# A change to a kernel

A Trainium2 kernel in raw Bass. Each change is traced through the code before it is run; then its result is given, and at the end why.

## The inputs

From the reference program:

~~~python
kernel_name = 'mk_cond_resid_d4_seqx_r2_3b558b'
~~~

The reference program's inputs, by name, type and shape:

~~~text
x: float32 [32, 128, 512]
itok_B_0_2: int32 [32]
itok_B_0_6: int32 [32]
condB_zX: float32 [32]
condB_zY: float32 [32]
condB_zR: float32 [32]
itok_B_0_7: int32 [32]
L0_cond_W1: float32 [512, 128]
L0_cond_b1: float32 [128]
L0_cond_v: float32 [128]
L1_cond_down_w: float32 [8, 512, 128]
L1_cond_down_b: float32 [8, 128]
L1_cond_up_w: float32 [8, 128, 512]
L1_cond_up_b: float32 [8, 512]
L1_cond_ln_g: float32 [8, 512]
L1_cond_ln_b: float32 [8, 512]
L3_cond_W1: float32 [512, 2048]
L3_cond_b1: float32 [2048]
L3_cond_W2: float32 [2048, 384]
L3_cond_b2: float32 [384]
L3_cond_We: float32 [8, 2048, 128]
L3_cond_be: float32 [8, 128]
~~~

## The kernel

This version passes the check below. Parts that the changes do not touch are left out, as marked.

~~~python
from contextlib import ExitStack
import concourse.bass as bass
from concourse import mybir
F32 = mybir.dt.float32
F32R = mybir.dt.float32r
I32 = mybir.dt.int32
BF16 = mybir.dt.bfloat16
ALU = mybir.AluOpType
ACT = mybir.ActivationFunctionType
AX = mybir.AxisListType
P = 128
NSEQ = 32
D = 512
DC = D // P
NPAIR = NSEQ // 2
TOK = 2 * P
HID = 2048
HC = HID // P
SH = 384
EX = 128
NPROF = 8
NEXP = 8
NEG = -1e30
# ... lines 24 to 38 stand in the diff
        def psum(name, shape):
            return ctx.enter_context(nc.psum_tensor(name, shape, F32))
        def sem(name):
            return ctx.enter_context(nc.semaphore(name))
        w1_hi = sb("w1_hi", [P, HC, DC, P], F32R)
# ... lines 44 to 65 stand in the diff
        ub_sb = sb("ub_sb", [P, D])
        lng_sb = sb("lng_sb", [P, D])
        lnb_sb = sb("lnb_sb", [P, D])
# ... lines 69 to 91 stand in the diff
        cnt = sb("cnt", [P, NSEQ])
        rows = sb("rows", [P, 2])
        half = sb("half", [P, 1])
# ... lines 95 to 97 left out
        rden = sb("rden", [P, 2])
# ... lines 99 to 104 stand in the diff
        sc = psum("sc", [P, 2, TOK])
        small = psum("small", [P, 4, P])
        turn = psum("turn", [P, DC, P])
        wide = psum("wide", [P, D])
# ... lines 109 to 115 stand in the diff
        w_in = [sem("w_in0"), sem("w_in1")]
        e_in = [sem(f"e_in{i}") for i in range(ESLOTS)]
        w1_hi_made, w1_lo_made = sem("w1_hi_made"), sem("w1_lo_made")
        w2_hi_made, w2_lo_made = sem("w2_hi_made"), sem("w2_lo_made")
        e_hi_made, e_lo_made = sem("e_hi_made"), sem("e_lo_made")
        xT_in, x_in = sem("xT_in"), sem("x_in")
        dw_in, uw_in = sem("dw_in"), sem("uw_in")
        ub_in, lnb_in, lng_in = sem("ub_in"), sem("lnb_in"), sem("lng_in")
        be_in = sem("be_in")
# ... lines 125 to 138 stand in the diff
        h_done, gelu_made = sem("h_done"), sem("gelu_made")
# ... lines 140 to 146 stand in the diff
            def index(row, k):
                return nc.sync.value_load(idx[0:1, row, bass.ds(k, 1)], min_val=0, max_val=7)
            def load_xT(s):
# ... lines 150 to 164 stand in the diff
            def load_biases(e, k):
                need(sp, xb_made, 2 * k)
                sp.dma_start(ub_sb[:, :], every(ub, e)).then_inc(ub_in, 16)
                sp.dma_start(lnb_sb[:, :], every(lnb, e)).then_inc(lnb_in, 16)
            def load_gain(e, k):
                need(sp, scaled_made, k)
                sp.dma_start(lng_sb[:, :], every(lng, e)).then_inc(lng_in, 16)
            def load_expert_bias(es, p):
                need(sp, res_made, 4 * p)
                for j in range(2):
                    sp.dma_start(be_sb[:, j, :], every(be, es[j])).then_inc(be_in, 16)
            def load_weights(w, es):
# ... lines 177 to 183 stand in the diff
                sp.dma_start(st[:, W1C + EX:W1C + EX + SH], w2[rows_, :]).then_inc(w_in[w % 2], 16)
                for j in range(2):
                    at = W1C + j * (EX + SH)
                    sp.dma_start(st[:, at:at + EX],
                                 we[bass.ds(es[j], 1), rows_, :].rearrange("a p n -> p (a n)")).then_inc(w_in[w % 2], 16)
            def load_experts(p, c, es):
                slot = c % ESLOTS
                if isinstance(p, int) and p == 1 and c < ESLOTS:
                    sp.wait_ge(w1_lo_made, HC)
                    sp.wait_ge(w2_lo_made, HC)
                else:
                    sp.wait_ge(e_lo_made, EPER * (p - 1) + c - ESLOTS + 1)
                for j in range(2):
                    sp.dma_start(estage[:, slot, :, j, :],
                                 we[bass.ds(es[j], 1), 2 * c * P:2 * (c + 1) * P, :].rearrange(
                                     "a (h p) n -> p (a h) n", p=P)).then_inc(e_in[slot], 16)
            def store(p):
                for j in range(2):
                    sp.wait_ge(sum_made, 4 * p + 2 * j + 2)
                    sp.dma_start(out[bass.ds(2 * p + j, 1)].rearrange("a p n -> p (a n)"), res[:, j, :]).then_inc(stored, 16)
            def step(p, front, mlp):
                s = p + 1
                more = front and not (isinstance(s, int) and s == NPAIR - 1)
                if mlp:
                    es = [index(1, 2 * p + j) for j in range(2)]
                if mlp and front:
                    es_next = [index(1, 2 * s + j) for j in range(2)]
                if front:
# ... lines 212 to 275 stand in the diff
            with nc.sync.Fori(1, NPAIR - 2) as p:
# ... lines 277 to 280 left out
            sp.wait_ge(stored, 16 * NSEQ)
        @block.gpsimd
        def _(pool):
            def fill(tile, value):
                pool.memset(tile, value).then_inc(masks_made, 1)
# ... lines 286 to 292 stand in the diff
                pool.affine_select(out=tile, in_=tile, compare_op=op, fill=value, base=base,
                                   pattern=[[step_f, n]], channel_multiplier=step_p).then_inc(masks_made, 1)
# ... lines 295 to 341 stand in the diff
                step(p, True, True)
            step(NPAIR - 1, False, True)
        @block.scalar
# ... lines 345 to 351 stand in the diff
                act.wait_ge(e_in[c % ESLOTS], 64 * (p - 1) + 32 * (c // ESLOTS) + 32)
                act.wait_ge(out_done, HC * (p - 1) + 2 * c + 2)
                act.copy(experts_of(w2e_hi, c), estage[:, c % ESLOTS, :, :, :]).then_inc(e_hi_made, 1)
            def step(p, front, mlp):
                s = p + 1
                first = isinstance(p, int) and p == 0
                for t in range(HC):
                    if mlp:
                        n = HC * p + t
                        act.wait_ge(h_done, n + 1)
                        act.activation(h_slot(t), h_slot(t), ACT.Gelu, bias=b1_sb[:, t:t + 1]).then_inc(gelu_made, 1)
# ... lines 363 to 369 stand in the diff
                        for j in range(2):
                            act.activation(prob[:, j, :], prob[:, j, :], ACT.Exp, bias=nmax[:, j:j + 1],
# ... lines 372 to 395 stand in the diff
                        c = t // 2 + 1
                        if c < EPER and not first:
                            split_experts_hi(p, c)
                        if c == EPER and front:
                            split_experts_hi(p + 1, 0)
# ... lines 401 to 408 stand in the diff
                step(p, True, True)
            step(NPAIR - 1, False, True)
        @block.vector
        def _(dve):
            made = [0]
            def table(ins):
                made[0] += 1
# ... lines 416 to 430 stand in the diff
                table(dve.tensor_scalar(nzr[:, :], cnt[:, :], 0.0, None, ALU.is_equal))
                table(dve.tensor_scalar(qb[:, :], cnt[:, :], 1.0, None, ALU.is_equal))
                table(dve.tensor_tensor(cnt[:, :], nzr[:, :], qb[:, :], ALU.add))
# ... lines 434 to 450 stand in the diff
                                  experts_of(w2e_hi, c).bitcast(F32), ALU.subtract).then_inc(e_lo_made, 1)
            def add_residual(p):
                dve.wait_ge(out_done, HC * (p + 1))
                need(dve, res_made, 4 * (p + 1))
                for j, cols, at in ((0, slice(0, SH), EX), (0, slice(SH, D), 0), (1, slice(0, SH), 0), (1, slice(SH, D), SH)):
                    dve.tensor_tensor(res[:, j, cols], acc[j][:, at:at + cols.stop - cols.start], res[:, j, cols],
                                      ALU.add).then_inc(sum_made, 1)
            def step(p, front, mlp):
                s = p + 1
                first = isinstance(p, int) and p == 0
                for t in range(HC):
# ... lines 462 to 475 left out
                    if mlp:
# ... lines 477 to 482 left out
                        dve.tensor_tensor(h_lo[:, t % 2, :], h_slot(t), h_hi[:, t % 2, :].bitcast(F32),
                                          ALU.subtract).then_inc(h_lo_made, 1)
                    if front and t == 1:
                        need(dve, sc_done, s + 1)
                        need(dve, pen_made, 6 * (s + 1))
                        dve.tensor_tensor(prob[:, :, :], sc[:, 1, :].rearrange("p (j n) -> p j n", j=2), prob[:, :, :],
                                          ALU.add).then_inc(ms_made, 1)
                        need(dve, ms_made, s + 1)
# ... lines 491 to 496 stand in the diff
                        need(dve, den_made, s + 1)
# ... lines 498 to 545 stand in the diff
                        c = t // 2 + 1
                        if c < EPER and not first:
# ... lines 548 to 550 left out
                for j in range(2 if front else 0):
                    need(dve, x3T_hi_made, 2 * s + j + 1)
# ... lines 553 to 558 stand in the diff
                step(p, True, True)
# ... lines 560 to 562 left out
        def _(pe):
            def mlp_in(p, t):
                n = HC * p + t
                if isinstance(p, int) and p == 0:
                    pe.wait_ge(w1_lo_made, t + 1)
# ... lines 568 to 575 left out
            def mlp_out(p, t):
# ... lines 577 to 584 left out
                for j in range(2):
                    cols = slice(j * P, j * P + D)
# ... lines 587 to 590 left out
            def transposes(dst, src, done):
# ... lines 592 to 597 stand in the diff
                    need(pe, th_made, s)
                    for c in range(DC):
                        last = pe.matmul(sc[:, 0, :], l0_w1_sb[:, c, :], xT_v[:, c, :], start=(c == 0), stop=(c == DC - 1))
                    last.then_inc(hid_done, 1)
# ... lines 602 to 653 stand in the diff
                    if mlp and t == 0 and not (isinstance(p, int) and p == 0):
                        mlp_out(p - 1, HC - 1)
# ... lines 656 to 659 left out
                    if front and t == HC - 1:
                        for j in range(2):
                            need(pe, x3_made, 2 * s + j + 1)
                            if j == 0:
                                need(pe, x1T_made, 2 * s + 2)
# ... lines 665 to 673 stand in the diff
                step(p, True, True)
# ... lines 675 to 680 stand in the diff
    import numpy as np
    import concourse.bacc as bacc
    from concourse.bass_utils import run_bass_kernel_spmd as run
    def row(name):
        return np.ascontiguousarray(inputs[name]).reshape(1, -1)
    def same(name):
        return np.ascontiguousarray(inputs[name])
    x = same("x")
    arrays = {
# ... lines 690 to 702 stand in the diff
# ... lines 703 to 709 left out
~~~

## The check

Each version is built for the chip and then run in the instruction-level simulator with its race detector on. The run must end, and the outputs must be finite and agree with the reference within bounds. A version can fail by a data race, a semaphore race, a deadlock, NaN or inf, wrong values, a read of memory that it has not written, or a refusal by the build. The simulator fills memory that was never written with NaN and refuses most reads of bytes that still belong to an earlier tile. The race detector takes semaphore waits and drains, with what follows from them, as order. Queue order serves between TensorE's matmuls and transposes, except in the row-tile case below; on another engine it does not order a compute instruction's write after an earlier compute instruction's read, whatever the distance. It also counts as data races, when nothing orders them, two engines on one PSUM bank and 32-partition quadrant, reads included; two matmuls from different row tiles of one tiling mode into one bank and quadrant; and two Pool instructions in which different Q7 cores both read or both write the same 16 partitions, the cores being counted from each operand's start partition. A wait on an engine's compute instruction covers its earlier compute instructions. Most reads of SBUF or PSUM bytes last written under another tensor's name are refused, padding included.

## Change 1, to the kernel above

~~~diff
--- before.py
+++ after.py
@@ -24,15 +24,18 @@
 EPS = 1e-5
 W1C = DC * P
 W2C = EX + SH + EX
-ESLOTS = 4
+ESLOTS = 2
 EPER = HC // 2
-WEIGHTS_EARLY = 8
+WEIGHTS_EARLY = 13
+T_PT, T_POOL, T_TURN, T_DOWN, T_UP, T_LAP = (3, 5), (4, 6), (5, 7), (6, 8), (7, 9), (10, 12)
+T_NORM, T_X2 = (8, 10), (9, 11)
+T_RES = 3
 def need(eng, sem, n):
     if isinstance(n, int) and n <= 0:
         return
     eng.wait_ge(sem, n)
-def build(nc, x, xT, pt, prof, zX, zY, zR, expert, l0_w1, l0_b1, l0_v, dw, db, uw, ub, lng, lnb,
-          w1, b1T, w2, b2, we, be, out):
+def build(nc, x, xT, pt, prof, zXYR, expert, l0_w1, cols_in, dw, db, uw, ub, lng, lnb,
+          w1, w2, b2, we, be, out):
     with ExitStack() as ctx:
         def sb(name, shape, dt=F32):
             return ctx.enter_context(nc.sbuf_tensor(name, shape, dt))
@@ -44,22 +47,25 @@
         w1_lo = sb("w1_lo", [P, HC, DC, P], F32R)
         w2e_hi = sb("w2e_hi", [P, HC, W2C], F32R)
         w2e_lo = sb("w2e_lo", [P, HC, W2C], F32R)
-        stage = sb("stage", [P, 2, W1C + W2C])
-        estage = stage[:, :, :].rearrange("p a n -> p (a n)")[:, 0:ESLOTS * 2 * 2 * EX].rearrange(
-            "p (s h j n) -> p s h j n", s=ESLOTS, h=2, j=2)
+        stage = sb("stage", [P, W1C + W2C])
+        res_stage = sb("res_stage", [P, W1C + W2C])
+        wstage = [stage[:, :], res_stage[:, :]]
+        estage = stage[:, 0:ESLOTS * 2 * 2 * EX].rearrange("p (s h j n) -> p s h j n", s=ESLOTS, h=2, j=2)
+        res = res_stage[:, 0:2 * D].rearrange("p (j n) -> p j n", j=2)
         x3T_hi = sb("x3T_hi", [P, DC, TOK], F32R)
         x3T_lo = sb("x3T_lo", [P, DC, TOK], F32R)
         h_hi = sb("h_hi", [P, 2, TOK], F32R)
         h_lo = sb("h_lo", [P, 2, TOK], F32R)
         x3 = sb("x3", [P, 2, D])
-        res = sb("res", [P, 2, D])
         fm = sb("fm", [P, DC * TOK])
         xT_v = fm[:, :].rearrange("p (c n) -> p c n", c=DC)
         x1T_v = fm[:, :].rearrange("p (j c n) -> p j c n", j=2, c=DC)
         xt = sb("xt", [P, 2, D])
-        ya = sb("ya", [P, D])
-        xb = sb("xb", [P, D])
-        x2 = sb("x2", [P, D + 2])
+        ya = sb("ya", [P, 2, D])
+        wide_hi = sb("wide_hi", [P, D], F32R)
+        wide_lo = sb("wide_lo", [P, D], F32R)
+        side_hi = sb("side_hi", [P, P], F32R)
+        side_lo = sb("side_lo", [P, P], F32R)
         dw_sb = sb("dw_sb", [P, DC, P])
         uw_sb = sb("uw_sb", [P, D])
         db_sb = sb("db_sb", [P, 1])
@@ -69,23 +75,19 @@
         be_sb = sb("be_sb", [P, 2, EX])
         b2_sb = sb("b2_sb", [P, SH])
         th = sb("th", [P, TOK])
-        z = th[:, 0:P]
-        probT = th[:, P:2 * P]
         prob = sb("prob", [P, 2, P])
         l0_w1_sb = sb("l0_w1_sb", [P, DC, P])
         vrep = sb("vrep", [P, P])
         ident = sb("ident", [P, P])
         after = sb("after", [P, P], BF16)
         before = sb("before", [P, P], BF16)
-        lap = sb("lap", [P, P])
-        l0_b1_sb = sb("l0_b1_sb", [P, 1])
-        l0_v_sb = sb("l0_v_sb", [P, 1])
-        b1_sb = sb("b1_sb", [P, HC])
+        lap = sb("lap", [P, P], F32R)
+        cols = sb("cols", [P, HC + 2])
+        b1_sb, l0_b1_sb, l0_v_sb = cols[:, 0:HC], cols[:, HC:HC + 1], cols[:, HC + 1:HC + 2]
         idx = sb("idx", [1, 2, NSEQ], I32)
         pt_i = sb("pt_i", [P, NSEQ], I32)
-        zx = sb("zx", [P, NSEQ])
-        zy = sb("zy", [P, NSEQ])
-        zr = sb("zr", [P, NSEQ])
+        zxyr = sb("zxyr", [P, 3, NSEQ])
+        zx, zy, zr = (zxyr[:, i, :] for i in range(3))
         nzr = sb("nzr", [P, NSEQ])
         qb = sb("qb", [P, NSEQ])
         cp = sb("cp", [P, 3, NSEQ])
@@ -99,6 +101,7 @@
         stats = sb("stats", [P, 6])
         mv = sb("mv", [P, 2])
         vpe = sb("vpe", [P, 1])
+        warm = sb("warm", [P, 1])
         rstd = sb("rstd", [P, 1])
         acc = [psum("acc0", [P, D]), psum("acc1", [P, D])]
         h_ps = [psum("h_ps0", [P, D]), psum("h_ps1", [P, D])]
@@ -109,7 +112,7 @@
         turned = [turn[:, :, :], wide[:, :].rearrange("p (c n) -> p c n", c=DC)]
         def h_slot(t):
             return h_ps[t % 2][:, 0:TOK]
-        consts_in = sem("consts_in")
+        l0_in, par_in, b2_in = sem("l0_in"), sem("par_in"), sem("b2_in")
         idx_in = sem("idx_in")
         masks_made = sem("masks_made")
         tab = sem("tab")
@@ -125,14 +128,16 @@
         hid_done, th_made, sc_done = sem("hid_done"), sem("th_made"), sem("sc_done")
         pen_made, ms_made, nmax_made = sem("pen_made"), sem("ms_made"), sem("nmax_made")
         exp_made, den_made, rden_made = sem("exp_made"), sem("den_made"), sem("rden_made")
-        pT_done, pT_made, pool_done, x1_made = sem("pT_done"), sem("pT_made"), sem("pool_done"), sem("x1_made")
+        pT_done, pool_done, x1_made = sem("pT_done"), sem("pool_done"), sem("x1_made")
+        wide_hi_made, wide_lo_made = sem("wide_hi_made"), sem("wide_lo_made")
+        side_hi_made, side_lo_made = sem("side_hi_made"), sem("side_lo_made")
         xb_made = sem("xb_made")
         x1T_done, x1T_made = sem("x1T_done"), sem("x1T_made")
         down_done, z_made, up_done = sem("down_done"), sem("z_made"), sem("up_done")
         y_made, stats_made, mv_made = sem("y_made"), sem("stats_made"), sem("mv_made")
         eps_set, vpe_made, rstd_made = sem("eps_set"), sem("vpe_made"), sem("rstd_made")
         norm_made, scaled_made = sem("norm_made"), sem("scaled_made")
-        x2_made, pad_made = sem("x2_made"), sem("pad_made")
+        x2_made, edge_made = sem("x2_made"), sem("edge_made")
         nb_made, q_made, u_made = sem("nb_made"), sem("q_made"), sem("u_made")
         v_made, lap_done, x3_made = sem("v_made"), sem("lap_done"), sem("x3_made")
         x3T_done, x3T_hi_made, x3T_lo_made = sem("x3T_done"), sem("x3T_hi_made"), sem("x3T_lo_made")
@@ -140,7 +145,6 @@
         h_hi_made, h_lo_made = sem("h_hi_made"), sem("h_lo_made")
         out_done = sem("out_done")
         res_made, sum_made, stored = sem("res_made"), sem("sum_made"), sem("stored")
-        NCONST = 10
         block = ctx.enter_context(nc.Block())
         @block.sync
         def _(sp):
@@ -150,15 +154,16 @@
                 need(sp, down_done, 2 * s)
                 sp.dma_start(xT_v, xT[:, bass.ds(s * TOK, TOK)].rearrange("(c p) n -> p c n", p=P)).then_inc(xT_in, 16)
             def load_x(s):
-                need(sp, xb_made, 4 * s)
-                need(sp, x1T_done, 2 * s)
+                need(sp, wide_lo_made, 6 * s)
+                need(sp, u_made, 2 * s)
+                need(sp, nb_made, 2 * s)
                 sp.dma_start(xt[:, :, :], x[bass.ds(2 * s, 2)].rearrange("j p n -> p j n")).then_inc(x_in, 16)
             def load_down(e, k):
                 need(sp, z_made, k)
                 sp.dma_start(dw_sb[:, :, :], dw[bass.ds(e, 1)].rearrange("a (c p) n -> p (a c) n", p=P)).then_inc(dw_in, 16)
                 sp.dma_start(db_sb[:, :], db[bass.ds(e, 1)].rearrange("a (p o) -> p (a o)", o=1)).then_inc(dw_in, 16)
-            def load_up(e, k):
-                need(sp, up_done, k)
+            def load_up(e, split_before):
+                need(sp, wide_lo_made, split_before)
                 sp.dma_start(uw_sb[:, :], uw[bass.ds(e, 1)].rearrange("a p n -> p (a n)")).then_inc(uw_in, 16)
             def every(src, e):
                 return src[bass.ds(e, 1)].rearrange("a n -> (a n)").partition_broadcast(P)
@@ -177,7 +182,7 @@
                 if w >= 2:
                     sp.wait_ge(w1_lo_made, w - 1)
                     sp.wait_ge(w2_lo_made, w - 1)
-                st = stage[:, w % 2, :]
+                st = wstage[w % 2]
                 rows_ = slice(w * P, (w + 1) * P)
                 sp.dma_start(st[:, 0:W1C].rearrange("p (c n) -> p c n", c=DC),
                              w1[:, rows_].rearrange("(c p) n -> p c n", p=P)).then_inc(w_in[w % 2], 16)
@@ -212,64 +217,58 @@
                     e1 = index(0, 2 * s + 1)
                 if more:
                     e2 = index(0, 2 * s + 2)
+                first = isinstance(p, int) and p == 0
                 for t in range(HC):
-                    if mlp and t == 1 and not (isinstance(p, int) and p == 0):
+                    if mlp and t == 1 and not first:
                         store(p - 1)
                     if mlp and t % 2 == 0:
-                        c = t // 2 + 5
-                        first = isinstance(p, int) and p == 0
-                        if first and t == 8:
+                        c = t // 2 + 1 + ESLOTS
+                        if first and t == 6:
                             for cc in range(ESLOTS):
                                 load_experts(1, cc, es_next)
-                        if (not first and (c < EPER or front)) or (first and t == 14):
+                        if (not first and (c < EPER or front)) or (first and t == HC - 2):
                             load_experts(p + c // EPER, c % EPER, es if c < EPER else es_next)
+                    if mlp and front and t == 4:
+                        load_expert_bias(es_next, s)
                     if front and t == 5:
                         load_biases(e1, 2 * s + 1)
-                    if mlp and front and t == 6:
-                        load_expert_bias(es_next, s)
-                    if front and t == 7:
+                    if front and t == 6:
                         load_down(e1, 2 * s + 1)
+                        load_up(e1, 6 * s + 3)
                     if front and t == 8:
-                        load_up(e1, 2 * s + 1)
-                    if front and t == 9:
                         load_gain(e1, 2 * s + 1)
-                    if more and t == 11:
+                    if more and t == 9:
                         load_xT(s + 1)
                         load_down(e2, 2 * s + 2)
-                    if more and t == 12:
+                        load_up(e2, 6 * s + 4)
+                        load_biases(e2, 2 * s + 2)
+                    if more and t == 11:
+                        load_gain(e2, 2 * s + 2)
+                    if more and t == 13:
                         load_x(s + 1)
-                        load_up(e2, 2 * s + 2)
-                        load_biases(e2, 2 * s + 2)
-                    if more and t == 13:
-                        load_gain(e2, 2 * s + 2)
-                    if front and not mlp and t % 2 == 1 and t // 2 + 2 < WEIGHTS_EARLY:
-                        load_weights(t // 2 + 2, es_first)
-                    if front and not mlp and t == HC - 1:
-                        for w in range(WEIGHTS_EARLY, WEIGHTS_EARLY + 2):
-                            load_weights(w, es_first)
-                    if mlp and isinstance(p, int) and p == 0 and t + WEIGHTS_EARLY + 2 < HC:
-                        load_weights(t + WEIGHTS_EARLY + 2, es)
+                    if front and not mlp and 2 <= t < WEIGHTS_EARLY + 2:
+                        load_weights(t, es_first)
+                    if first and t == 0:
+                        load_weights(HC - 1, es)
+            load_xT(0)
+            sp.dma_start(l0_w1_sb[:, :, :], l0_w1.rearrange("(c p) n -> p c n", p=P)).then_inc(l0_in, 16)
+            sp.dma_start(cols[:, :], cols_in).then_inc(l0_in, 16)
+            sp.dma_start(pt_i[:, :], pt.rearrange("a n -> (a n)").partition_broadcast(P)).then_inc(par_in, 16)
             sp.dma_start(idx[:, 0, :], prof).then_inc(idx_in, 16)
             sp.dma_start(idx[:, 1, :], expert).then_inc(idx_in, 16)
-            load_xT(0)
-            sp.dma_start(l0_w1_sb[:, :, :], l0_w1.rearrange("(c p) n -> p c n", p=P)).then_inc(consts_in, 16)
-            sp.dma_start(l0_b1_sb[:, :], l0_b1).then_inc(consts_in, 16)
-            sp.dma_start(l0_v_sb[:, :], l0_v).then_inc(consts_in, 16)
-            sp.dma_start(pt_i[:, :], pt.rearrange("a n -> (a n)").partition_broadcast(P)).then_inc(consts_in, 16)
-            for dst, src in ((zx, zX), (zy, zY), (zr, zR)):
-                sp.dma_start(dst[:, :], src.rearrange("a n -> (a n)").partition_broadcast(P)).then_inc(consts_in, 16)
             load_x(0)
-            sp.dma_start(b1_sb[:, :], b1T).then_inc(consts_in, 16)
-            sp.dma_start(b2_sb[:, :], b2.rearrange("a n -> (a n)").partition_broadcast(P)).then_inc(consts_in, 16)
+            sp.dma_start(zxyr[:, :, :].rearrange("p a n -> p (a n)"),
+                         zXYR.rearrange("a n -> (a n)").partition_broadcast(P)).then_inc(par_in, 16)
             sp.wait_ge(idx_in, 32)
             e_first = index(0, 0)
             es_first = [index(1, j) for j in range(2)]
+            load_biases(e_first, 0)
             load_down(e_first, 0)
             load_up(e_first, 0)
-            load_biases(e_first, 0)
+            load_weights(0, es_first)
             load_gain(e_first, 0)
-            for w in range(2):
-                load_weights(w, es_first)
+            load_weights(1, es_first)
+            sp.dma_start(b2_sb[:, :], b2.rearrange("a n -> (a n)").partition_broadcast(P)).then_inc(b2_in, 16)
             load_expert_bias(es_first, 0)
             step(-1, True, False)
             step(0, True, True)
@@ -286,7 +285,8 @@
             fill(ident[:, :], 0.0)
             fill(after[:, :], 0.0)
             fill(before[:, :], 0.0)
-            fill(lap[:, :], 0.0)
+            lap_raw = ya[:, 0, 0:P]
+            fill(lap_raw, 0.0)
             fill(half[:, :], -0.5)
             pool.wait_ge(masks_made, 5)
             def mark(tile, value, base, step_p, step_f, op, n=P):
@@ -295,47 +295,48 @@
             mark(ident[:, :], 1.0, 0, 1, -1, ALU.not_equal)
             mark(after[:, :], 1.0, 0, 1, -1, ALU.is_ge)
             mark(before[:, :], 1.0, 0, -1, 1, ALU.is_ge)
-            mark(lap[:, :], -2.0, 0, 1, -1, ALU.not_equal)
+            mark(lap_raw, -2.0, 0, 1, -1, ALU.not_equal)
             pool.wait_ge(masks_made, 9)
-            mark(lap[:, :], 1.0, -1, 1, -1, ALU.not_equal)
+            mark(lap_raw, 1.0, -1, 1, -1, ALU.not_equal)
             pool.wait_ge(masks_made, 10)
-            mark(lap[:, :], 1.0, 1, 1, -1, ALU.not_equal)
+            mark(lap_raw, 1.0, 1, 1, -1, ALU.not_equal)
             pool.wait_ge(masks_made, 11)
-            mark(lap[:, 0:1], 2.0, -1, 1, 0, ALU.not_equal, 1)
-            mark(lap[:, P - 1:P], 2.0, -(P - 2), 1, 0, ALU.not_equal, 1)
+            pool.wait_ge(masks_made, 12)
+            mark(lap_raw[:, 0:1], 2.0, -1, 1, 0, ALU.not_equal, 1)
+            mark(lap_raw[:, P - 1:P], 2.0, -(P - 2), 1, 0, ALU.not_equal, 1)
+            pool.wait_ge(masks_made, 14)
+            pool.tensor_copy(lap[:, :], lap_raw).then_inc(masks_made, 1)
             def step(p, front, mlp):
                 s = p + 1
                 for t in range(HC):
-                    for j in range(2 if front else 0):
-                        k = 2 * s + j
-                        if t == (4, 10)[j]:
-                            need(pool, x1_made, k + 1)
-                            need(pool, v_made, k)
-                            need(pool, ub_in, 16 * (k + 1))
-                            pool.tensor_tensor(ya[:, :], xt[:, j, :], ub_sb[:, :], ALU.add).then_inc(xb_made, 1)
-                            need(pool, lnb_in, 16 * (k + 1))
-                            pool.tensor_tensor(xb[:, :], xt[:, j, :], lnb_sb[:, :], ALU.add).then_inc(xb_made, 1)
-                        if t == (7, 11)[j]:
-                            need(pool, vpe_made, k + 1)
-                            pool.tensor_tensor(rstd[:, :], vpe[:, :], half[:, :], ALU.pow).then_inc(rstd_made, 1)
-                        if t == (8, 12)[j]:
-                            need(pool, norm_made, k + 1)
-                            need(pool, lng_in, 16 * (k + 1))
-                            pool.tensor_tensor(ya[:, :], ya[:, :], lng_sb[:, :], ALU.mult).then_inc(scaled_made, 1)
-                        if t == (9, 13)[j]:
-                            need(pool, pad_made, k + 1)
-                            pool.tensor_tensor(ya[:, :], x2[:, 0:D], x2[:, 2:D + 2], ALU.add).then_inc(nb_made, 1)
-                            need(pool, q_made, k + 1)
-                            pool.tensor_tensor(xb[:, :], xb[:, :], x2[:, 1:D + 1], ALU.mult).then_inc(u_made, 1)
-                    if mlp and t == 5:
+                    if mlp and t == T_RES:
                         need(pool, stored, 32 * p)
                         need(pool, x3_made, 2 * (p + 1))
                         need(pool, be_in, 32 * (p + 1))
                         if isinstance(p, int) and p == 0:
-                            pool.wait_ge(consts_in, 16 * NCONST - 16)
+                            pool.wait_ge(b2_in, 16)
+                            pool.wait_ge(w1_lo_made, HC)
+                            pool.wait_ge(w2_lo_made, HC)
                         for j in range(2):
                             pool.tensor_tensor(res[:, j, 0:SH], x3[:, j, 0:SH], b2_sb[:, :], ALU.add).then_inc(res_made, 1)
                             pool.tensor_tensor(res[:, j, SH:D], x3[:, j, SH:D], be_sb[:, j, :], ALU.add).then_inc(res_made, 1)
+                    for j in range(2 if front else 0):
+                        k = 2 * s + j
+                        if t == T_POOL[j]:
+                            need(pool, x1_made, k + 1)
+                            need(pool, v_made, k - 1)
+                            need(pool, ub_in, 16 * (k + 1))
+                            pool.tensor_tensor(ya[:, j, :], xt[:, j, :], ub_sb[:, :], ALU.add).then_inc(xb_made, 1)
+                            need(pool, lnb_in, 16 * (k + 1))
+                            need(pool, x3T_done, 2 * s)
+                            need(pool, res_made, 4 * s)
+                            pool.tensor_tensor(x3[:, j, :], xt[:, j, :], lnb_sb[:, :], ALU.add).then_inc(xb_made, 1)
+                        if t == T_UP[j]:
+                            need(pool, vpe_made, k + 1)
+                            pool.tensor_tensor(rstd[:, :], vpe[:, :], half[:, :], ALU.pow).then_inc(rstd_made, 1)
+                        if t == T_X2[j]:
+                            need(pool, x2_made, k + 1)
+                            pool.tensor_tensor(ya[:, j, 1:D - 1], xt[:, j, 0:D - 2], xt[:, j, 2:D], ALU.add).then_inc(nb_made, 1)
             step(-1, True, False)
             step(0, True, True)
             with nc.gpsimd.Fori(1, NPAIR - 1) as p:
@@ -345,7 +346,7 @@
         def _(act):
             def split_weights_hi(w):
                 act.wait_ge(w_in[w % 2], 64 * (w // 2 + 1))
-                st = stage[:, w % 2, :]
+                st = wstage[w % 2]
                 act.copy(w1_hi[:, w, :, :], st[:, 0:W1C].rearrange("p (c n) -> p c n", c=DC)).then_inc(w1_hi_made, 1)
                 act.copy(w2e_hi[:, w, :], st[:, W1C:W1C + W2C]).then_inc(w2_hi_made, 1)
             def split_experts_hi(p, c):
@@ -363,7 +364,6 @@
                     if front and t == 0:
                         need(act, hid_done, s + 1)
                         need(act, sc_done, s)
-                        need(act, up_done, 2 * s)
                         act.activation(th[:, :], sc[:, 0, :], ACT.Tanh, bias=l0_b1_sb[:, 0:1]).then_inc(th_made, 1)
                     if front and t == 1:
                         need(act, nmax_made, s + 1)
@@ -372,24 +372,45 @@
                                            accum_out=esum[:, j:j + 1]).then_inc(exp_made, 1)
                     for j in range(2 if front else 0):
                         k = 2 * s + j
-                        if t == (3, 7)[j]:
+                        if t == T_PT[j]:
+                            need(act, x_in, 16 * (s + 1))
+                            if j == 0:
+                                need(act, lap_done, k)
+                            else:
+                                need(act, pool_done, k)
+                            act.copy(wide_hi[:, :], xt[:, j, :]).then_inc(wide_hi_made, 1)
+                            if j == 0:
+                                need(act, up_done, k)
                             need(act, pT_done, k + 1)
-                            need(act, pool_done, k)
-                            act.copy(probT, small[:, 0, :]).then_inc(pT_made, 1)
-                        if t == (5, 9)[j]:
+                            act.copy(side_hi[:, :], small[:, 0, :]).then_inc(side_hi_made, 1)
+                        if t == T_TURN[j]:
                             need(act, x1T_done, k + 1)
                             act.copy(x1T_v[:, j, :, :], turn[:, :, :]).then_inc(x1T_made, 1)
-                        if t == (6, 10)[j]:
+                        if t == T_DOWN[j]:
+                            need(act, uw_in, 16 * (k + 1))
+                            if j == 0:
+                                need(act, pool_done, k + 2)
+                            else:
+                                need(act, up_done, k)
+                            act.copy(wide_hi[:, :], uw_sb[:, :]).then_inc(wide_hi_made, 1)
                             need(act, down_done, k + 1)
                             need(act, dw_in, 32 * (k + 1))
-                            need(act, up_done, k)
-                            act.activation(z, small[:, 1, :], ACT.Relu, bias=db_sb[:, 0:1]).then_inc(z_made, 1)
-                        if t == (9, 13)[j]:
+                            act.activation(small[:, 1, :], small[:, 1, :], ACT.Relu, bias=db_sb[:, 0:1]).then_inc(z_made, 1)
+                            need(act, z_made, k + 1)
+                            act.copy(side_hi[:, :], small[:, 1, :]).then_inc(side_hi_made, 1)
+                        if t == T_X2[j]:
                             need(act, x2_made, k + 1)
-                            act.activation(xb[:, :], x2[:, 1:D + 1], ACT.Identity, bias=qb[:, bass.ds(k, 1)],
+                            if j == 0:
+                                need(act, up_done, k + 2)
+                            else:
+                                need(act, lap_done, k)
+                            act.copy(wide_hi[:, :], xt[:, j, :]).then_inc(wide_hi_made, 1)
+                            if isinstance(k, int) and k == 0:
+                                act.wait_ge(tab, TAB_OPS)
+                            act.activation(x3[:, j, :], xt[:, j, :], ACT.Identity, bias=qb[:, bass.ds(k, 1)],
                                            scale=nzr[:, bass.ds(k, 1)]).then_inc(q_made, 1)
-                    if front and not mlp and t % 2 == 1:
-                        split_weights_hi(t // 2)
+                    if front and not mlp and 2 <= t < WEIGHTS_EARLY + 2:
+                        split_weights_hi(t - 2)
                     if first and t + WEIGHTS_EARLY < HC:
                         split_weights_hi(t + WEIGHTS_EARLY)
                     if mlp and t % 2 == 0:
@@ -401,8 +422,9 @@
                 for j in range(2 if front else 0):
                     need(act, x3T_done, 2 * s + j + 1)
                     act.copy(x3T_hi[:, :, j * P:(j + 1) * P], turned[j]).then_inc(x3T_hi_made, 1)
-            act.wait_ge(consts_in, 16 * NCONST - 16)
-            act.wait_ge(tab, TAB_OPS)
+            act.wait_ge(masks_made, 5)
+            act.activation(warm[:, :], half[:, :], ACT.Tanh)
+            act.wait_ge(l0_in, 32)
             step(-1, True, False)
             step(0, True, True)
             with nc.scalar.Fori(1, NPAIR - 1) as p:
@@ -416,15 +438,16 @@
                 ins.then_inc(tab, 1)
                 dve.wait_ge(tab, made[0])
             def setup():
-                dve.wait_ge(consts_in, 16 * NCONST - 16)
+                dve.wait_ge(l0_in, 32)
                 table(dve.memset(vrep[:, :], 1.0))
                 table(dve.tensor_scalar(vrep[:, :], vrep[:, :], l0_v_sb[:, 0:1], None, ALU.mult))
+                dve.wait_ge(par_in, 32)
                 table(dve.tensor_copy(cnt[:, :], pt_i[:, :]))
                 table(dve.tensor_scalar(cp[:, 0, :], cnt[:, :], 0.0, NEG, ALU.is_equal, ALU.mult))
                 table(dve.tensor_scalar(cp[:, 1, :], cnt[:, :], 1.0, NEG, ALU.is_equal, ALU.mult))
                 table(dve.tensor_tensor(cp[:, 2, :], cp[:, 0, :], cp[:, 1, :], ALU.add))
                 table(dve.tensor_scalar(cp[:, 2, :], cp[:, 2, :], -1.0, NEG, ALU.mult, ALU.add))
-                dve.wait_ge(masks_made, 13)
+            def setup_counts():
                 table(dve.tensor_reduce(rows[:, 0:1], after[:, :], AX.X, ALU.add))
                 table(dve.tensor_reduce(rows[:, 1:2], before[:, :], AX.X, ALU.add))
                 table(dve.tensor_scalar(rows[:, :], rows[:, :], -1.0, float(P), ALU.mult, ALU.add))
@@ -434,17 +457,23 @@
                 table(dve.tensor_scalar(cnt[:, :], cnt[:, :], -float(P - 1), float(P - 1), ALU.mult, ALU.add))
                 table(dve.scalar_tensor_tensor(cnt[:, :], nzr[:, :], rows[:, 0:1], cnt[:, :], ALU.mult, ALU.add))
                 table(dve.scalar_tensor_tensor(cnt[:, :], qb[:, :], rows[:, 1:2], cnt[:, :], ALU.mult, ALU.add))
-                table(dve.tensor_scalar(nzr[:, :], zr[:, :], -1.0, None, ALU.mult))
-                table(dve.tensor_scalar(qb[:, :], zr[:, :], 1.0, None, ALU.add))
-                table(dve.scalar_tensor_tensor(qb[:, :], zx[:, :], -2.0, qb[:, :], ALU.mult, ALU.add))
+                table(dve.tensor_scalar(nzr[:, :], zr, -1.0, None, ALU.mult))
+                table(dve.tensor_scalar(qb[:, :], zr, 1.0, None, ALU.add))
+                table(dve.scalar_tensor_tensor(qb[:, :], zx, -2.0, qb[:, :], ALU.mult, ALU.add))
             def split_weights_lo(w):
-                st = stage[:, w % 2, :]
+                st = wstage[w % 2]
                 dve.wait_ge(w1_hi_made, w + 1)
                 dve.tensor_tensor(w1_lo[:, w, :, :], st[:, 0:W1C].rearrange("p (c n) -> p c n", c=DC),
                                   w1_hi[:, w, :, :].bitcast(F32), ALU.subtract).then_inc(w1_lo_made, 1)
                 dve.wait_ge(w2_hi_made, w + 1)
                 dve.tensor_tensor(w2e_lo[:, w, :], st[:, W1C:W1C + W2C], w2e_hi[:, w, :].bitcast(F32),
                                   ALU.subtract).then_inc(w2_lo_made, 1)
+            def split_wide_lo(source, w):
+                need(dve, wide_hi_made, w + 1)
+                dve.tensor_tensor(wide_lo[:, :], source, wide_hi[:, :].bitcast(F32), ALU.subtract).then_inc(wide_lo_made, 1)
+            def split_side_lo(source, v):
+                need(dve, side_hi_made, v + 1)
+                dve.tensor_tensor(side_lo[:, :], source, side_hi[:, :].bitcast(F32), ALU.subtract).then_inc(side_lo_made, 1)
             def split_experts_lo(p, c):
                 dve.wait_ge(e_hi_made, EPER * (p - 1) + c + 1)
                 dve.tensor_tensor(experts_of(w2e_lo, c), estage[:, c % ESLOTS, :, :, :],
@@ -491,6 +520,8 @@
                         need(dve, exp_made, 2 * s)
                         dve.tensor_reduce(nmax[:, :], prob[:, :, :], AX.X, ALU.max, negate=True).then_inc(nmax_made, 1)
                     if front and t == 2:
+                        if not mlp:
+                            setup_counts()
                         need(dve, exp_made, 2 * s + 2)
                         need(dve, x1_made, 2 * s)
                         dve.tensor_tensor(den[:, :], esum[:, :], cnt[:, bass.ds(2 * s, 2)], ALU.mult).then_inc(den_made, 1)
@@ -498,48 +529,60 @@
                         dve.reciprocal(rden[:, :], den[:, :]).then_inc(rden_made, 1)
                     for j in range(2 if front else 0):
                         k = 2 * s + j
-                        if t == (4, 8)[j]:
+                        if t == T_PT[j]:
+                            split_wide_lo(xt[:, j, :], 6 * s + j)
+                            split_side_lo(small[:, 0, :], 4 * s + j)
+                        if t == T_POOL[j]:
                             need(dve, pool_done, k + 1)
                             need(dve, rden_made, s + 1)
-                            need(dve, x_in, 16 * (s + 1))
+                            need(dve, wide_lo_made, 6 * s + j + 1)
                             dve.scalar_tensor_tensor(xt[:, j, :], wide[:, :], rden[:, j:j + 1], xt[:, j, :],
                                                      ALU.mult, ALU.add).then_inc(x1_made, 1)
-                        if t == (7, 11)[j]:
+                        if t == T_DOWN[j]:
+                            split_wide_lo(uw_sb[:, :], 6 * s + 2 + j)
+                            split_side_lo(small[:, 1, :], 4 * s + 2 + j)
+                        if t == T_UP[j]:
                             need(dve, up_done, k + 1)
                             need(dve, xb_made, 2 * k + 1)
-                            dve.tensor_tensor(ya[:, :], wide[:, :], ya[:, :], ALU.add).then_inc(y_made, 1)
+                            dve.tensor_tensor(ya[:, j, :], wide[:, :], ya[:, j, :], ALU.add).then_inc(y_made, 1)
                             need(dve, y_made, k + 1)
-                            dve.bn_stats(stats[:, :], ya[:, :]).then_inc(stats_made, 1)
+                            dve.bn_stats(stats[:, :], ya[:, j, :]).then_inc(stats_made, 1)
                             need(dve, stats_made, k + 1)
                             dve.memset(vpe[:, :], EPS).then_inc(eps_set, 1)
                             dve.bn_aggr(mv[:, :], stats[:, :]).then_inc(mv_made, 1)
                             need(dve, eps_set, k + 1)
                             need(dve, mv_made, k + 1)
                             dve.tensor_tensor(vpe[:, :], mv[:, 1:2], vpe[:, :], ALU.add).then_inc(vpe_made, 1)
-                        if t == (8, 12)[j]:
+                        if t == T_NORM[j]:
                             need(dve, rstd_made, k + 1)
-                            dve.tensor_scalar(ya[:, :], ya[:, :], mv[:, 0:1], rstd[:, 0:1], ALU.subtract,
+                            dve.tensor_scalar(ya[:, j, :], ya[:, j, :], mv[:, 0:1], rstd[:, 0:1], ALU.subtract,
                                               ALU.mult).then_inc(norm_made, 1)
-                        if t == (9, 13)[j]:
+                            need(dve, norm_made, k + 1)
+                            need(dve, lng_in, 16 * (k + 1))
+                            dve.tensor_tensor(ya[:, j, :], ya[:, j, :], lng_sb[:, :], ALU.mult).then_inc(scaled_made, 1)
+                        if t == T_X2[j]:
                             need(dve, scaled_made, k + 1)
                             need(dve, xb_made, 2 * k + 2)
-                            need(dve, lap_done, k)
-                            need(dve, u_made, k)
-                            dve.tensor_tensor(x2[:, 1:D + 1], ya[:, :], xb[:, :], ALU.add).then_inc(x2_made, 1)
+                            need(dve, x1T_done, k + 1)
+                            dve.tensor_tensor(xt[:, j, :], ya[:, j, :], x3[:, j, :], ALU.add).then_inc(x2_made, 1)
                             need(dve, x2_made, k + 1)
-                            dve.tensor_copy(x2[:, 0:D + 2:D + 1], x2[:, 2:D:D - 3]).then_inc(pad_made, 1)
-                        if t == (10, 14)[j]:
+                            dve.tensor_scalar(ya[:, j, 0:D:D - 1], xt[:, j, 1:D - 1:D - 3], 2.0, None,
+                                              ALU.mult).then_inc(edge_made, 1)
+                            split_wide_lo(xt[:, j, :], 6 * s + 4 + j)
+                            need(dve, q_made, k + 1)
+                            dve.tensor_tensor(x3[:, j, :], x3[:, j, :], xt[:, j, :], ALU.mult).then_inc(u_made, 1)
+                        if t == T_LAP[j]:
                             need(dve, u_made, k + 1)
-                            need(dve, res_made, 4 * s)
-                            need(dve, x3T_done, 2 * s)
-                            dve.scalar_tensor_tensor(x3[:, j, :], ya[:, :], zx[:, bass.ds(k, 1)], xb[:, :],
+                            need(dve, edge_made, k + 1)
+                            need(dve, nb_made, k + 1)
+                            dve.scalar_tensor_tensor(x3[:, j, :], ya[:, j, :], zx[:, bass.ds(k, 1)], x3[:, j, :],
                                                      ALU.mult, ALU.add).then_inc(v_made, 1)
                             need(dve, v_made, k + 1)
                             need(dve, lap_done, k + 1)
                             dve.scalar_tensor_tensor(x3[:, j, :], wide[:, :], zy[:, bass.ds(k, 1)], x3[:, j, :],
                                                      ALU.mult, ALU.add).then_inc(x3_made, 1)
-                    if front and not mlp and t % 2 == 1:
-                        split_weights_lo(t // 2)
+                    if front and not mlp and 2 <= t < WEIGHTS_EARLY + 2:
+                        split_weights_lo(t - 2)
                     if first and t + WEIGHTS_EARLY < HC:
                         split_weights_lo(t + WEIGHTS_EARLY)
                     if mlp and t % 2 == 0:
@@ -553,6 +596,7 @@
                     dve.tensor_tensor(x3T_lo[:, :, j * P:(j + 1) * P], turned[j],
                                       x3T_hi[:, :, j * P:(j + 1) * P].bitcast(F32), ALU.subtract).then_inc(x3T_lo_made, 1)
             setup()
+            dve.wait_ge(masks_made, MASK_OPS)
             step(-1, True, False)
             step(0, True, True)
             with nc.vector.Fori(1, NPAIR - 1) as p:
@@ -592,6 +636,10 @@
                 for c in range(DC):
                     last = pe.transpose(dst[:, c, :], src[:, c * P:(c + 1) * P], ident[:, :])
                 last.then_inc(done, 1)
+            def split_product(dst, done):
+                pe.matmul(dst, side_hi[:, :], wide_hi[:, :], start=True, stop=False)
+                pe.matmul(dst, side_hi[:, :], wide_lo[:, :], start=False, stop=False)
+                pe.matmul(dst, side_lo[:, :], wide_hi[:, :], start=False, stop=True).then_inc(done, 1)
             def front_piece(s, t):
                 if t == 0:
                     need(pe, xT_in, 16 * (s + 1))
@@ -602,52 +650,54 @@
                 if t == 1:
                     need(pe, th_made, s + 1)
                     need(pe, ms_made, s)
+                    if isinstance(s, int) and s == 0:
+                        pe.wait_ge(tab, 2)
                     pe.matmul(sc[:, 1, :], vrep[:, :], th[:, :], start=True, stop=True).then_inc(sc_done, 1)
                 for j in range(2):
                     k = 2 * s + j
-                    if t == (3, 7)[j]:
+                    if t == T_PT[j]:
                         need(pe, exp_made, k + 1)
-                        need(pe, z_made, k)
+                        need(pe, side_lo_made, 4 * s + j)
                         pe.transpose(small[:, 0, :], prob[:, j, :], ident[:, :]).then_inc(pT_done, 1)
-                    if t == (4, 8)[j]:
-                        need(pe, pT_made, k + 1)
-                        need(pe, x_in, 16 * (s + 1))
+                    if t == T_POOL[j]:
+                        need(pe, side_lo_made, 4 * s + j + 1)
+                        need(pe, wide_lo_made, 6 * s + j + 1)
                         if j == 0:
                             need(pe, x3T_lo_made, 2 * s)
                         else:
-                            need(pe, y_made, k)
-                        pe.matmul(wide[:, :], probT, xt[:, j, :], start=True, stop=True).then_inc(pool_done, 1)
-                    if t == (5, 9)[j]:
+                            need(pe, x1_made, k)
+                        split_product(wide[:, :], pool_done)
+                    if t == T_TURN[j]:
                         need(pe, x1_made, k + 1)
                         if j == 0:
                             need(pe, x3T_lo_made, 2 * s)
                         else:
                             need(pe, x1T_made, k)
                         transposes(turn, xt[:, j, :], x1T_done)
-                    if t == (6, 10)[j]:
+                    if t == T_DOWN[j]:
                         need(pe, x1T_made, k + 1)
                         need(pe, dw_in, 32 * (k + 1))
-                        need(pe, pT_made, (2 * s + 1, 2 * s + 2)[j])
-                        need(pe, z_made, k)
+                        need(pe, side_lo_made, 4 * s + j + 2)
                         for c in range(DC):
                             last = pe.matmul(small[:, 1, :], dw_sb[:, c, :], x1T_v[:, j, c, :], start=(c == 0),
                                              stop=(c == DC - 1))
                         last.then_inc(down_done, 1)
-                    if t == (7, 11)[j]:
-                        need(pe, z_made, k + 1)
-                        need(pe, uw_in, 16 * (k + 1))
-                        if j == 0:
-                            need(pe, x1_made, k + 1)
-                        else:
-                            need(pe, x3_made, k)
-                        pe.matmul(wide[:, :], z, uw_sb[:, :], start=True, stop=True).then_inc(up_done, 1)
-                    if t == (10, 14)[j]:
-                        need(pe, x2_made, k + 1)
+                    if t == T_UP[j]:
+                        need(pe, side_lo_made, 4 * s + j + 3)
+                        need(pe, wide_lo_made, 6 * s + j + 3)
                         if j == 0:
                             need(pe, x1_made, k + 2)
                         else:
-                            need(pe, y_made, k + 1)
-                        pe.matmul(wide[:, :], lap[:, :], x2[:, 1:D + 1], start=True, stop=True).then_inc(lap_done, 1)
+                            need(pe, y_made, k)
+                        split_product(wide[:, :], up_done)
+                    if t == T_LAP[j]:
+                        need(pe, wide_lo_made, 6 * s + j + 5)
+                        if j == 0:
+                            need(pe, y_made, k + 2)
+                        else:
+                            need(pe, x3_made, k)
+                        pe.matmul(wide[:, :], lap[:, :], wide_hi[:, :], start=True, stop=False)
+                        pe.matmul(wide[:, :], lap[:, :], wide_lo[:, :], start=False, stop=True).then_inc(lap_done, 1)
             def step(p, front, mlp):
                 s = p + 1
                 for t in range(HC):
@@ -665,9 +715,8 @@
                             transposes(turned[j], x3[:, j, :], x3T_done)
                     if mlp and t > 0:
                         mlp_out(p, t - 1)
-            pe.wait_ge(consts_in, 16 * NCONST - 16)
-            pe.wait_ge(masks_made, 13)
-            pe.wait_ge(tab, TAB_OPS)
+            pe.wait_ge(masks_made, MASK_OPS)
+            pe.wait_ge(l0_in, 32)
             step(-1, True, False)
             step(0, True, True)
             with nc.tensor.Fori(1, NPAIR - 1) as p:
@@ -675,6 +724,7 @@
             step(NPAIR - 1, False, True)
             mlp_out(NPAIR - 1, HC - 1)
 TAB_OPS = 19
+MASK_OPS = 15
 def experts_of(w2e, c):
     return w2e[:, 2 * c:2 * c + 2, :].rearrange("p h (b n) -> p h b n", n=EX)[:, :, 0:5:4, :]
 def kernel(**inputs):
@@ -690,13 +740,15 @@
         "x": x,
         "xT": np.ascontiguousarray(x.reshape(NSEQ * P, D).T),
         "pt": row("itok_B_0_2"), "prof": row("itok_B_0_6"),
-        "zX": row("condB_zX"), "zY": row("condB_zY"), "zR": row("condB_zR"),
+        "zXYR": np.concatenate([row("condB_zX"), row("condB_zY"), row("condB_zR")], axis=1),
         "expert": row("itok_B_0_7"),
-        "l0_w1": same("L0_cond_W1"), "l0_b1": same("L0_cond_b1").reshape(P, 1), "l0_v": same("L0_cond_v").reshape(P, 1),
+        "l0_w1": same("L0_cond_W1"),
+        "cols": np.ascontiguousarray(np.concatenate([same("L3_cond_b1").reshape(HC, P), row("L0_cond_b1"),
+                                                     row("L0_cond_v")]).T),
         "dw": same("L1_cond_down_w"), "db": same("L1_cond_down_b"),
         "uw": same("L1_cond_up_w"), "ub": same("L1_cond_up_b"),
         "lng": same("L1_cond_ln_g"), "lnb": same("L1_cond_ln_b"),
-        "w1": same("L3_cond_W1"), "b1T": np.ascontiguousarray(same("L3_cond_b1").reshape(HC, P).T),
+        "w1": same("L3_cond_W1"),
         "w2": same("L3_cond_W2"), "b2": row("L3_cond_b2"),
         "we": same("L3_cond_We"), "be": same("L3_cond_be"),
     }
~~~

### Trace

1. Hunks, in order.
- Constants: `ESLOTS` 4 to 2, `WEIGHTS_EARLY` 8 to 13, `T_*` tables; the signature takes `zXYR` and `cols_in`.
- Buffers: `stage` halves, `res_stage` also holds `res`; `ya` has two halves; `xb`, `x2`, `z`, `probT` go; `wide_hi/lo`, `side_hi/lo` appear; `lap` becomes F32R; `cols`, `zxyr`, `warm` are new.
- Semaphores: `consts_in` becomes `l0_in`, `par_in`, `b2_in`; `pT_made` and `pad_made` go; wide, side and edge semaphores come.
- SP: load guards, slot schedule and startup order.
- Pool: `lap_raw = ya[:, 0, 0:P]`, changed waits on `masks_made`, a `tensor_copy` into `lap`, new step body.
- ACT: `warm`, splits of wide and side operands.
- DVE: `setup_counts`, low halves, in-place `xt`, edge columns.
- PE: `split_product`, a two-pass Laplacian, waits on `MASK_OPS`.
- Host: `MASK_OPS = 15`, packed arrays.

2. Does the build still find space? In 4-byte words per partition: the weights take 8192 + 8192 + 10240 + 10240 = 36864. The two stages are 2304, x3T 2048, h 1024, x3, fm, xt and ya 4096, wide and side 1280, dw and uw 1024, biases 1536, be and b2 640, th and prob 512, l0_w1 512, masks and vrep 512, and the small tables roughly 450. That is about 52800 words, or 211200 bytes, against about 212,800. The exact small sum has left-out lines, so the difference is taken too. The version before had stage 2304, res 1024, ya 512, xb 512 and x2 514, which is 4866; the new one has 2304 + 1024 + 1280 = 4608. The larger buffers shrink by 258 words, while the added `warm` is one word and the column tensors merge. Space is no obstacle.

3. Are the new operands legal? `small[:, 1, :]` in place on ACT is fp32 in PSUM, which ScalarE may write. Pool touches only `ya`, `xt`, `x3`, `lap` and other SBUF tensors. Each DVE split has one PSUM input at most. `split_product` passes F32R on both sides, written as F32R by ACT and DVE; `lap` is written as F32R by Pool. `ya[:, j, 0:D:D - 1]` names columns 0 and 511, and `xt[:, j, 1:D - 1:D - 3]` names 1 and 510: two and two. No refusal follows from these.

4. Host shapes: `cols` concatenates [16,128], [1,128] and [1,128] and transposes to [128,18], equal to `HC + 2`. `zXYR` has 96 elements and `zxyr` has 3 by 32. Both match.

5. Startup semaphores: `l0_in` gets `l0_w1` and `cols`, 32 in all, and ACT, DVE and PE wait for 32. `par_in` gets `pt` and `zXYR`, 32, and DVE waits for 32. `b2_in` reaches 16. Full counts are waited for in each case, so partial DMA completions do no harm.

6. Pool's mask chain, counted by hand. The helper `fill` increments `masks_made` once and `mark` issues one `affine_select` with one increment.
- Fills of `ident`, `after`, `before`, `lap_raw`, `half`: value 5. `pool.wait_ge(masks_made, 5)` passes.
- Marks of `ident`, `after`, `before`, `lap_raw` with -2.0: value 9. `wait_ge(masks_made, 9)` passes.
- `mark(lap_raw, 1.0, -1, ...)`: 10. Its wait passes.
- `mark(lap_raw, 1.0, 1, ...)`: 11. `wait_ge(masks_made, 11)` passes.
- Directly after stands `pool.wait_ge(masks_made, 12)`. No instruction lies between the two waits. The next increments are the two edge marks, behind this wait on the same queue.

7. Can another increment supply the twelfth? The old chain is the check on the count: 5, 9, 10, 11, then two edge marks, 13, and both PE and DVE waited for `masks_made, 13` in the passing version. So no hidden increment raised the total there. The diff adds one increment, on the `tensor_copy` into `lap`, and it is later than the wait. ACT's `warm` activation has no `then_inc`. DVE's `table` increments `tab`. SP increments only its own DMA semaphores. The hunk covering the fills spans seven old lines, all shown, and the marks' hunk is contiguous, so no line between them is unseen.

8. The totals agree with this reading: real increments are 5 + 4 + 1 + 1 + 2 + 1 = 14, while `MASK_OPS = 15` and `pool.wait_ge(masks_made, 14)` before the copy expect one more. Even past the wait for 12, the edge marks would bring 13, short of 14. Waits for three separate counts, 12, 14 and 15, are therefore unsatisfiable.

9. What do the other engines do? PE begins with `pe.wait_ge(masks_made, MASK_OPS)`, so no matmul starts. DVE finishes `setup()` and stops at the same count. ACT passes `masks_made, 5`, runs `warm`, and stops at `hid_done`. SP issues the startup loads, then in `step(-1)` at t = 2 waits for `w1_lo_made` of 1, which DVE never gives. Every queue is stuck on the first pass.

10. Does a race or an unwritten read come earlier? `warm` reads `half`, whose fill is covered by 5. Marks of `lap_raw` are spaced by 9 and 10. DVE's table operations wait on `tab` one by one; `vrep` reads `l0_v_sb` after 32; `cnt` reads `pt_i` after `par_in` 32. The weights loaded early go to `stage` and `res_stage`, disjoint and with no reader yet. `load_down(e_first, 0)` and the rest write buffers for the first time. Index reads follow `idx_in, 32`. Nothing earlier fails.

11. Later places, briefly. `res` lies over `res_stage`, and Pool's first write waits for `w1_lo_made, HC` and `w2_lo_made, HC`, which closes the alias with weight 15. Pool's `ya[:, 0, 0:P]` as `lap_raw` is rewritten at t = 4 by the same engine after the copy, and its `x1_made` wait descends from PE's wait on the mask count. These matter only if the chain got through, and it does not.

12. Weighing: the wait for 12 with 11 increments available is met on every schedule, in the setup part, before any output exists. No earlier race was found. The forecast is a hang, with Pool at the wait for 12 and PE and DVE at the wait for 15.

Verdict before the run: it deadlocks (chance of passing: 2 in 100).

### Result

The version deadlocked.

~~~text
DeadlockException: Deadlock detected!
simulate(): machine quiescent with 23 timeline(s) still parked — deadlock:
  core 0 I-1175: parked on SemWait { wait: SyncWait { sync_type: semaphore, id: 104, ant_name: Some("masks_made"), wait_mode: sem_ge_imm, wait_value: Some(12), wait_reg: None }, receive_overhead_ns: 8 }
  core 0 I-1303: parked on SemWait { wait: SyncWait { sync_type: semaphore, id: 124, ant_name: Some("hid_done"), wait_mode: sem_ge_imm, wait_value: Some(1), wait_reg: None }, receive_overhead_ns: 8 }
  core 0 I-160: parked on SemWait { wait: SyncWait { sync_type: semaphore, id: 111, ant_name: Some("w1_lo_made"), wait_mode: sem_ge_imm, wait_value: Some(1), wait_reg: None }, receive_overhead_ns: 0 }
[cut]
~~~

## Trying a fix

Steps 6 to 8 found this: I-1175 is Pool's wait for `masks_made` 12, with 11 available. The counts must become 13 and 14; the mask arithmetic lacks no operation. Separately, `ESLOTS = 2` gives each `e_in` slot four loads, 128 per pair, against `64 * (p - 1)`.

~~~diff
--- before.py
+++ after.py
@@ -302,8 +302,7 @@
             mark(lap_raw, 1.0, 1, 1, -1, ALU.not_equal)
             pool.wait_ge(masks_made, 11)
-            pool.wait_ge(masks_made, 12)
             mark(lap_raw[:, 0:1], 2.0, -1, 1, 0, ALU.not_equal, 1)
             mark(lap_raw[:, P - 1:P], 2.0, -(P - 2), 1, 0, ALU.not_equal, 1)
-            pool.wait_ge(masks_made, 14)
+            pool.wait_ge(masks_made, 13)
             pool.tensor_copy(lap[:, :], lap_raw).then_inc(masks_made, 1)
             def step(p, front, mlp):
@@ -351,5 +350,5 @@
                 act.copy(w2e_hi[:, w, :], st[:, W1C:W1C + W2C]).then_inc(w2_hi_made, 1)
             def split_experts_hi(p, c):
-                act.wait_ge(e_in[c % ESLOTS], 64 * (p - 1) + 32 * (c // ESLOTS) + 32)
+                act.wait_ge(e_in[c % ESLOTS], 128 * (p - 1) + 32 * (c // ESLOTS) + 32)
                 act.wait_ge(out_done, HC * (p - 1) + 2 * c + 2)
                 act.copy(experts_of(w2e_hi, c), estage[:, c % ESLOTS, :, :, :]).then_inc(e_hi_made, 1)
@@ -725,5 +724,5 @@
             mlp_out(NPAIR - 1, HC - 1)
 TAB_OPS = 19
-MASK_OPS = 15
+MASK_OPS = 14
 def experts_of(w2e, c):
     return w2e[:, 2 * c:2 * c + 2, :].rearrange("p h (b n) -> p h b n", n=EX)[:, :, 0:5:4, :]
~~~

Both edge marks bring 13, the copy brings 14, and PE and DVE wait for exactly that. From pair 2 on, the old `e_in` wait could pass before its load; 128 per pair matches four loads of 32, so each wait stays satisfiable. No buffer grows. The printed wide, side and PSUM guards recount cleanly. The remaining risk is a fault in the long steady state that the startup hang hid, or one resting on left-out lines. Chance of passing: 84 in 100.

The patched version passed the check.

The run confirms that the mask counts now match their waits and that the whole program ends with right values; it was not run on a chip. The patch cures the hang without adding order to the mask chain and gives up nothing of the change. The `e_in` hunk was not tested alone, so the run does not prove it needed; by the code, 128 per pair is the right count.

## Why change 1 failed

The rule, from the code: a wait for at least a count can end only if enough increments stand before it on its own queue or can come from another queue. Here none can. Before the change the wait for 11 was followed by the edge marks, and the total was 13, the number that PE and DVE waited for. A chip would hang too (not run); the Trainium skill's page "Debugging Trainium Hangs" names unsatisfiable semaphore waits as a usual cause.

The second rule concerns the expert slots, though no run showed that fault. A wait on a reused slot whose semaphore only counts up has to count all earlier loads into it and the load that it waits for. With `ESLOTS = 4` a slot took two loads per pair, so 64 was right; halving the slots doubled that.

The trace in hindsight. The forecast was right. Steps 6 and 7 decided it, by counting 11 increments before the wait for 12 and using the old total of 13 to exclude a hidden one; both hold. The result settles the doubt of step 7.

One gap: the trace never tested the wait `64 * (p - 1) + 32 * (c // ESLOTS) + 32` against `ESLOTS = 2`. At p = 2, c = 0 it asks for 96 while the loads of the first pair have already brought 128, so the copy need not follow its own load, which brings 160. The hang hid this, and no run showed it; the patched version asks for 160 there. Step 2 rested partly on left-out small buffers.

To carry over. When a setup chain of masks gains or loses an operation, recount every increment up to each wait on the issuing queue, and the total against the constant that other engines wait for. When a slot count changes, recompute literal multipliers in waits that were derived from it.
